# Engine assignment of the start-up zero fills in a raw-Bass graph-convolution kernel

A Trainium2 kernel in raw Bass, reviewed for correctness before it was run.

## The reference

~~~python
import numpy as np
import jax
import jax.numpy as jnp
def _softmax(x, axis=-1):
    return jax.nn.softmax(x, axis=axis)
def _gelu(x):
    return jax.nn.gelu(x, approximate=True)
def _silu(x):
    return jax.nn.silu(x)
def _sigmoid(x):
    return jax.nn.sigmoid(x)
def _layernorm(x, axis=-1, eps=1e-05):
    m = jnp.mean(x, axis=axis, keepdims=True)
    v = jnp.var(x, axis=axis, keepdims=True)
    return (x - m) / jnp.sqrt(v + eps)
def _scatter_add(tgt, idx, src, axis=0):
    return tgt.at[idx].add(src)
def _segment_sum(src, seg, n):
    return jax.ops.segment_sum(src, seg, n)
kernel_name = 'mk_adj_preln_d1_adj_r2_39692c'
def setup_inputs(seed: int=0):
    np.random.seed(seed)
    _w = jnp.asarray
    def _rec_inputs():
        import jax
        import jax.numpy as jnp
        _gk = jax.random.key(seed)
        x = -0.001547 + 1.001 * jax.random.normal(jax.random.fold_in(_gk, 1), (64, 128, 128), jnp.float32)
        _w = (1.0 + jnp.arange(128, dtype=jnp.float32)) ** (-0.5)
        _w = _w / _w.mean()
        _pij = jnp.clip(0.125 * _w[:, None] * _w[None, :], 0.0, 1.0)
        _a = jax.random.uniform(jax.random.fold_in(_gk, 2), (64, 128, 128)) < _pij
        _a = jnp.logical_or(_a, jnp.swapaxes(_a, -1, -2))
        _a = jnp.logical_or(_a, jnp.eye(128, dtype=bool))
        _af = _a.astype(jnp.float32)
        _af = _af * jax.random.uniform(jax.random.fold_in(_gk, 3), (64, 128, 128), jnp.float32, 0.05, 4.99997)
        adj = _af
        return (x, adj)
    x, adj = _rec_inputs()
    def _L0_gnn_setup():
        import jax, jax.numpy as jnp
        import numpy as np
        B, N, NAB, NF, NG = (8, 128, 128, 128, 64)
        CUTOFF = 5.0
        LN2 = float(np.log(2.0))
        def ssp(x):
            return jax.nn.softplus(x) - LN2
        key = jax.random.key(seed)
        ks = jax.random.split(key, 12)
        r = jax.random.normal(ks[0], (B, N, NAB), dtype=jnp.float32)
        e = jax.random.uniform(ks[1], (B, N, N), dtype=jnp.float32) * CUTOFF
        A = (jax.random.uniform(ks[2], (B, N, N)) < 0.3).astype(jnp.float32)
        s = 0.05
        W1 = jax.random.normal(ks[3], (NF, NG), dtype=jnp.float32) * s
        b1 = jnp.zeros((NF,), jnp.float32)
        W2 = jax.random.normal(ks[4], (NF, NF), dtype=jnp.float32) * s
        b2 = jnp.zeros((NF,), jnp.float32)
        Wa = jax.random.normal(ks[5], (NF, NAB), dtype=jnp.float32) * s
        Wd1 = jax.random.normal(ks[6], (NAB, NF), dtype=jnp.float32) * s
        bd1 = jnp.zeros((NAB,), jnp.float32)
        Wd2 = jax.random.normal(ks[7], (NAB, NAB), dtype=jnp.float32) * s
        bd2 = jnp.zeros((NAB,), jnp.float32)
        return {'r': r, 'e': e, 'A': A, 'W1': W1, 'b1': b1, 'W2': W2, 'b2': b2, 'Wa': Wa, 'Wd1': Wd1, 'bd1': bd1, 'Wd2': Wd2, 'bd2': bd2}
    _L0_gnn_all = _L0_gnn_setup()
    _L0_gnn_in = {k: v for k, v in _L0_gnn_all.items() if k in ('W1', 'b1', 'W2', 'b2', 'Wa', 'Wd1', 'bd1', 'Wd2', 'bd2')}
    del _L0_gnn_all
    return {'x': x, 'adj': adj, 'L0_gnn_W1': _L0_gnn_in['W1'], 'L0_gnn_b1': _L0_gnn_in['b1'], 'L0_gnn_W2': _L0_gnn_in['W2'], 'L0_gnn_b2': _L0_gnn_in['b2'], 'L0_gnn_Wa': _L0_gnn_in['Wa'], 'L0_gnn_Wd1': _L0_gnn_in['Wd1'], 'L0_gnn_bd1': _L0_gnn_in['bd1'], 'L0_gnn_Wd2': _L0_gnn_in['Wd2'], 'L0_gnn_bd2': _L0_gnn_in['bd2']}
def reference(x, adj, L0_gnn_W1, L0_gnn_b1, L0_gnn_W2, L0_gnn_b2, L0_gnn_Wa, L0_gnn_Wd1, L0_gnn_bd1, L0_gnn_Wd2, L0_gnn_bd2):
    import jax
    import jax.numpy as jnp
    def _L0_gnn_ref(r, e, A, W1, b1, W2, b2, Wa, Wd1, bd1, Wd2, bd2):
        import jax, jax.numpy as jnp
        import numpy as np
        B, N, NAB, NF, NG = (8, 128, 128, 128, 64)
        CUTOFF = 5.0
        LN2 = float(np.log(2.0))
        def ssp(x):
            return jax.nn.softplus(x) - LN2
        offsets = jnp.linspace(0.0, CUTOFF, NG, dtype=jnp.float32)
        width = offsets[1] - offsets[0]
        coeff = -0.5 / (width * width)
        diff = e[:, :, :, None] - offsets
        g = jnp.exp(coeff * diff * diff)
        h = ssp(jnp.einsum('bijg,fg->bijf', g, W1) + b1)
        Wf = jnp.einsum('bijf,gf->bijg', h, W2) + b2
        rf = jnp.einsum('bjd,fd->bjf', r, Wa)
        Am = A[:, :, :, None]
        Wf = Wf * Am
        y = jnp.einsum('bjf,bijf->bif', rf, Wf * Am)
        y = ssp(jnp.einsum('bif,df->bid', y, Wd1) + bd1)
        y = jnp.einsum('bid,ed->bie', y, Wd2) + bd2
        return y
    h = jnp.maximum(_layernorm(x, axis=-1), 0.0)
    x = x + _L0_gnn_ref(h, adj, adj, L0_gnn_W1, L0_gnn_b1, L0_gnn_W2, L0_gnn_b2, L0_gnn_Wa, L0_gnn_Wd1, L0_gnn_bd1, L0_gnn_Wd2, L0_gnn_bd2)
    return x
_drawn_inputs = setup_inputs
def setup_inputs(seed=0):
    import zlib
    import numpy as np
    out = dict(_drawn_inputs(seed))
    spreads = {'L0_gnn_b1': (0.0, 0.1),
     'L0_gnn_b2': (0.0, 0.1),
     'L0_gnn_bd1': (0.0, 0.346),
     'L0_gnn_bd2': (0.0, 0.1)}
    factors = {}
    for name, (base, spread) in spreads.items():
        noise = np.random.default_rng([zlib.crc32(name.encode()), seed]).standard_normal(out[name].shape)
        drawn = base * np.exp(spread * noise) if base else spread * noise
        out[name] = jnp.asarray(drawn.astype(out[name].dtype))
    for name, factor in factors.items():
        out[name] = (out[name] * factor).astype(out[name].dtype)
    return out
~~~

## The kernel before

This version failed with a data race:

~~~text
RaceCondition: Serialization hazard (Pool instruction with Q7 core 0 writing SBUF partitions 64-79 then Pool instruction with Q7 core 4 writing SBUF partitions 64-79): the earlier instruction is Pool instruction #5 and engine Pool is only synchronized with Pool instructions through #4 when the current instruction issues; two Q7 cores both reading, or both writing, the same 16 SBUF partitions at the same time can corrupt data and hang the Pool engine (seen on trn2 hardware). Make the Pool engine wait for the earlier instruction's completion before it issues the current one.
Earlier instruction:
I-134 :  PL Memset out=[dt.float32@w1_lo_set+8192:[[128, 64], [1, 128]]] mode=Const constant=0  update:S[w1_zeroed]++1
Current instruction:
I-136 :  PL Memset out=[dt.float32@diag_set:[[4096, 128], [1, 4096]]] mode=Const constant=0  update:S[diag_zeroed]++1
~~~

~~~python
import concourse.bass as bass
from concourse import mybir
from contextlib import ExitStack
B, N, F, M = 64, 128, 128, 64
P = 128
ROWS_PER_TILE = 8
TILES = N // ROWS_PER_TILE
GROUPS = 4
ROWS = N // GROUPS
HALF = GROUPS * N
CHUNK = 4
CHUNKS = B // CHUNK
CUTOFF = 5.0
WIDTH = CUTOFF / (M - 1)
COEFF = -0.5 / (WIDTH * WIDTH)
LN2 = 0.6931471805599453
EXP_CEILING = 2.0 ** 60
EPS = 1e-5
def gnn_kernel(nc, x_t, adj_t, dist_rows, w1_t, w2_t, wa_t, wd1_t, wd2_t, b1, b2, bd1, bd2,
               neg_offsets, selectors, identity, out_t):
    fp32 = mybir.dt.float32
    bf16 = mybir.dt.bfloat16
    ALU = mybir.AluOpType
    ACT = mybir.ActivationFunctionType
    AX = mybir.AxisListType.X
    ctx = ExitStack()
    with ctx:
        def sb(name, shape, dt=fp32):
            return ctx.enter_context(nc.sbuf_tensor(name, shape, dt))
        def ps(name, shape):
            return ctx.enter_context(nc.psum_tensor(name, shape, fp32))
        def sem(name):
            return ctx.enter_context(nc.semaphore(name))
        x_sb = sb("x_sb", [P, B, F])
        y_sb = sb("y_sb", [P, B, F])
        rf_sb = sb("rf_sb", [P, B, F])
        a2_sb = sb("a2_sb", [P, B, N])
        w1_lo = sb("w1_lo", [P, F])
        w1_hi = sb("w1_hi", [P, F])
        w2_sb = sb("w2_sb", [P, F])
        wa_sb = sb("wa_sb", [P, F])
        wd1_sb = sb("wd1_sb", [P, F])
        wd2_sb = sb("wd2_sb", [P, F])
        b1_col = sb("b1_col", [P, 1])
        b1_shift = sb("b1_shift", [P, 1])
        bd1_col = sb("bd1_col", [P, 1])
        bd1_shift = sb("bd1_shift", [P, 1])
        b2_all = sb("b2_all", [P, F])
        bd2_all = sb("bd2_all", [P, F])
        offs_col = sb("offs_col", [P, 1])
        half_col = sb("half_col", [P, 1])
        eps_col = sb("eps_col", [P, 1])
        sel_sb = sb("sel_sb", [3 * ROWS, TILES, P], bf16)
        ident = sb("ident", [P, P])
        mean = sb("mean", [P, B])
        var = sb("var", [P, B])
        rstd = sb("rstd", [P, B])
        dist_in = sb("dist_in", [ROWS, 2, HALF])
        dist_rest = sb("dist_rest", [ROWS, HALF])
        dist_mid = sb("dist_mid", [ROWS, HALF], bf16)
        dist3 = sb("dist3", [3 * ROWS, 2, HALF], bf16)
        sq = sb("sq", [P, HALF])
        gauss = sb("gauss", [P, 2, HALF])
        soft = sb("soft", [P, 2, 2 * HALF])
        h = sb("h", [P, 2, 2 * HALF])
        msg = sb("msg", [P, 2, 2, HALF])
        diag = sb("diag", [P, N, ROWS])
        z_ps = ps("z_ps", [P, 2, 2 * HALF])
        dist_ps = ps("dist_ps", [P, HALF])
        filt_ps = ps("filt_ps", [P, 2, HALF])
        y_ps = ps("y_ps", [P, HALF])
        weights_in = sem("weights_in")
        x_in = [sem(f"x_in{c}") for c in range(4)]
        adj_in = [sem(f"adj_in{c}") for c in range(4)]
        consts_set = sem("consts_set")
        w1_zeroed = sem("w1_zeroed")
        w1_in = sem("w1_in")
        norm_step = sem("norm_step")
        centred_sq = sem("centred_sq")
        std_done = sem("std_done")
        normed = sem("normed")
        a2_done = sem("a2_done")
        xt_ready = sem("xt_ready")
        relu_done = sem("relu_done")
        rf_ready = sem("rf_ready")
        rf_done = sem("rf_done")
        b2_ready = sem("b2_ready")
        b2_done = sem("b2_done")
        dist_loaded = sem("dist_loaded")
        dist_split = sem("dist_split")
        dist_ready = sem("dist_ready")
        sq_done = sem("sq_done")
        gauss_done = sem("gauss_done")
        z_ready = sem("z_ready")
        exp_done = sem("exp_done")
        clamp_done = sem("clamp_done")
        ln_done = sem("ln_done")
        h_done = sem("h_done")
        filt_ready = sem("filt_ready")
        msg_done = sem("msg_done")
        summed = sem("summed")
        y_ready = sem("y_ready")
        y_done = sem("y_done")
        diag_zeroed = sem("diag_zeroed")
        diag_set = sem("diag_set")
        xb_done = sem("xb_done")
        yt_ready = sem("yt_ready")
        yt_done = sem("yt_done")
        zd_ready = sem("zd_ready")
        ed_done = sem("ed_done")
        cd_done = sem("cd_done")
        ld_done = sem("ld_done")
        hd_done = sem("hd_done")
        o_ready = sem("o_ready")
        o_done = sem("o_done")
        out_written = sem("out_written")
        FILT_CREDIT, MSG_CREDIT = 2, 4
        QB = B // 4
        def bank(k):
            return z_ps[:, k // 2, (k % 2) * HALF:(k % 2 + 1) * HALF]
        xt_bank = [bank(0), bank(1)]
        rf_bank = [bank(2), bank(3)]
        b2_bank = [filt_ps[:, 0, :], filt_ps[:, 1, :]]
        xt_buf = [h[:, 0, 0:HALF], h[:, 0, HALF:2 * HALF]]
        yt_buf = [gauss[:, 0, :], gauss[:, 1, :]]
        sd_buf = [soft[:, 0, 0:HALF], soft[:, 0, HALF:2 * HALF]]
        hd_buf = [h[:, 0, 0:HALF], h[:, 0, HALF:2 * HALF]]
        yt_bank, zd_bank = xt_bank, rf_bank
        o_bank = b2_bank
        def chunk(t, g):
            return t[:, g * CHUNK:(g + 1) * CHUNK, :]
        def as_batches(ap):
            return ap.rearrange("p (b f) -> p b f", b=CHUNK)
        block = ctx.enter_context(nc.Block())
        @block.sync
        def _(sp):
            for c in range(4):
                sp.dma_start(x_sb[:, c * QB:(c + 1) * QB, :], x_t[:, c * QB:(c + 1) * QB, :]).then_inc(x_in[c], 16)
            for dst, src in ((wa_sb, wa_t), (w2_sb, w2_t), (wd1_sb, wd1_t), (wd2_sb, wd2_t), (ident, identity),
                             (b1_col, b1), (bd1_col, bd1), (offs_col, neg_offsets)):
                sp.dma_start(dst[:, :], src).then_inc(weights_in, 16)
            sp.dma_start(b2_all[:, :], b2.partition_broadcast(P)).then_inc(weights_in, 16)
            sp.dma_start(bd2_all[:, :], bd2.partition_broadcast(P)).then_inc(weights_in, 16)
            sp.dma_start(sel_sb[:, :, :], selectors).then_inc(weights_in, 16)
            for c in range(4):
                sp.dma_start(a2_sb[:, c * QB:(c + 1) * QB, :], adj_t[:, c * QB:(c + 1) * QB, :]).then_inc(adj_in[c], 16)
            sp.wait_ge(w1_zeroed, 2)
            sp.dma_start(w1_lo[0:M, :], w1_t).then_inc(w1_in, 16)
            sp.dma_start(w1_hi[M:2 * M, :], w1_t).then_inc(w1_in, 16)
            sp.dma_start(dist_in[:, 0, :], dist_rows[:, 0, :]).then_inc(dist_loaded, 16)
            sp.dma_start(dist_in[:, 1, :], dist_rows[:, 1, :]).then_inc(dist_loaded, 16)
            with sp.Fori(2, B) as b:
                sp.wait_ge(dist_split, b - 1)
                sp.dma_start(dist_in[:, b % 2, :], dist_rows[:, b, :]).then_inc(dist_loaded, 16)
            for g in range(CHUNKS):
                sp.wait_ge(o_done, g + 1)
                sp.dma_start(chunk(out_t, g), chunk(x_sb, g)).then_inc(out_written, 16)
            sp.wait_ge(out_written, 16 * CHUNKS)
        WEIGHTS = 16 * 11
        @block.gpsimd
        def _(pool):
            nc.gpsimd.memset(w1_lo[M:2 * M, :], 0.0).then_inc(w1_zeroed, 1)
            nc.gpsimd.memset(w1_hi[0:M, :], 0.0).then_inc(w1_zeroed, 1)
            nc.gpsimd.memset(diag[:, :, :], 0.0).then_inc(diag_zeroed, 1)
            def split(b, buf):
                src = dist_in[:, buf, :]
                nc.gpsimd.tensor_copy(dist3[0:ROWS, buf, :], src)
                pool.drain()
                nc.gpsimd.tensor_tensor(dist_rest[:, :], src, dist3[0:ROWS, buf, :], ALU.subtract)
                pool.drain()
                nc.gpsimd.tensor_copy(dist_mid[:, :], dist_rest[:, :])
                pool.drain()
                nc.gpsimd.tensor_copy(dist3[ROWS:2 * ROWS, buf, :], dist_mid[:, :])
                nc.gpsimd.tensor_tensor(dist3[2 * ROWS:3 * ROWS, buf, :], dist_rest[:, :], dist_mid[:, :],
                                        ALU.subtract)
                pool.drain().then_inc(dist_split, 1)
            def set_diag(b, q):
                r = ROWS // 4
                blocks = diag[:, :, :].rearrange("p (c r) s -> p c (r s)", c=GROUPS)
                first = q * r * (ROWS + 1)
                to = blocks[:, :, first:first + (r - 1) * (ROWS + 1) + 1:ROWS + 1]
                nc.gpsimd.tensor_copy(to, a2_sb[:, b, :].rearrange("p (c r) -> p c r", c=GROUPS)
                                      [:, :, q * r:(q + 1) * r]).then_inc(diag_set, 1)
            pool.wait_ge(dist_loaded, 16)
            split(0, 0)
            pool.wait_ge(diag_zeroed, 1)
            pool.wait_ge(a2_done, 4)
            for q in range(4):
                set_diag(0, q)
            pool.wait_ge(dist_loaded, 32)
            pool.wait_ge(dist_split, 1)
            split(1, 1)
            pool.wait_ge(x_in[3], 16)
            pool.wait_ge(normed, 4)
            pool.wait_ge(weights_in, WEIGHTS)
            for g in range(CHUNKS):
                nc.gpsimd.tensor_tensor(chunk(x_sb, g), chunk(x_sb, g),
                                        bd2_all[:, None, :].broadcast_to([P, CHUNK, F]), ALU.add).then_inc(xb_done, 1)
            with pool.Fori(1, B) as b:
                for q in range(4):
                    pool.wait_ge(summed, MSG_CREDIT + 2 * TILES * (b - 1) + 8 * (q + 1))
                    set_diag(b, q)
                    if q == 0:
                        with pool.If(b < B - 1):
                            pool.wait_ge(dist_loaded, 16 * (b + 2))
                            pool.wait_ge(dist_split, b + 1)
                            split(b + 1, (b + 1) % 2)
            pool.sem_inc(dist_split, 1)
        @block.vector
        def _(dve):
            nc.vector.memset(half_col[:, :], 0.5).then_inc(consts_set, 1)
            nc.vector.memset(eps_col[:, :], EPS).then_inc(consts_set, 1)
            dve.sem_inc(msg_done, FILT_CREDIT)
            step = [0]
            def own(instruction):
                step[0] += 1
                instruction.then_inc(norm_step, 1)
                dve.wait_ge(norm_step, step[0])
            def quarter(t, c):
                return t[:, c * QB:(c + 1) * QB, :]
            def over_features(col):
                return col[:, :, None].broadcast_to([P, QB, F])
            for c in range(4):
                q = slice(c * QB, (c + 1) * QB)
                dve.wait_ge(x_in[c], 16)
                own(nc.vector.tensor_reduce(mean[:, q], quarter(x_sb, c), AX, ALU.add))
                own(nc.vector.tensor_scalar(mean[:, q], mean[:, q], 1.0 / F, None, ALU.mult))
                own(nc.vector.tensor_tensor(quarter(y_sb, c), quarter(x_sb, c), over_features(mean[:, q]), ALU.subtract))
            centred = step[0]
            for c in range(4):
                q = slice(c * QB, (c + 1) * QB)
                dve.wait_ge(centred_sq, c + 1)
                own(nc.vector.tensor_reduce(var[:, q], quarter(rf_sb, c), AX, ALU.add))
            dve.wait_ge(std_done, 1)
            own(nc.vector.reciprocal(rstd[:, :], rstd[:, :]))
            for c in range(4):
                q = slice(c * QB, (c + 1) * QB)
                nc.vector.tensor_tensor(quarter(y_sb, c), quarter(y_sb, c), over_features(rstd[:, q]),
                                        ALU.mult).then_inc(normed, 1)
            dve.wait_ge(weights_in, WEIGHTS)
            own(nc.vector.tensor_scalar(b1_shift[:, :], b1_col[:, :], -LN2, None, ALU.add))
            own(nc.vector.tensor_scalar(bd1_shift[:, :], bd1_col[:, :], -LN2, None, ALU.add))
            for g in range(CHUNKS + 1):
                if g < CHUNKS:
                    dve.wait_ge(rf_ready, g + 1)
                    nc.vector.tensor_copy(chunk(rf_sb, g), as_batches(rf_bank[g % 2])).then_inc(rf_done, 1)
                if g > 0:
                    dve.wait_ge(b2_ready, g)
                    nc.vector.tensor_tensor(chunk(y_sb, g - 1), as_batches(b2_bank[(g - 1) % 2]),
                                            b2_all[:, None, :].broadcast_to([P, CHUNK, F]), ALU.mult).then_inc(b2_done, 1)
            def clamp(tile, buf):
                dve.wait_ge(exp_done, tile + 1)
                nc.vector.tensor_scalar(soft[:, buf, :], soft[:, buf, :], EXP_CEILING, None, ALU.min).then_inc(clamp_done, 1)
            clamp(0, 0)
            with dve.Fori(0, B) as b:
                for n in range(TILES):
                    t = b * TILES + n
                    buf = n % 2
                    dve.wait_ge(ln_done, t + 1)
                    nc.vector.scalar_tensor_tensor(out=h[:, buf, :], in0=z_ps[:, buf, :], scalar=b1_shift[:, 0:1],
                                                   in1=soft[:, buf, :], op0=ALU.add, op1=ALU.max).then_inc(h_done, 1)
                    clamp(t + 1, 1 - buf)
                    for u in range(2):
                        dve.wait_ge(filt_ready, 2 * t + u + 1)
                        dve.wait_ge(summed, 2 * t + u + 1)
                        nc.vector.tensor_tensor(msg[:, buf, u, :].rearrange("p (c f) -> p c f", c=GROUPS),
                                                filt_ps[:, u, :].rearrange("p (c f) -> p c f", c=GROUPS),
                                                rf_sb[:, b, None, :].broadcast_to([P, GROUPS, F]),
                                                ALU.mult).then_inc(msg_done, 1)
                dve.wait_ge(y_ready, b + 1)
                nc.vector.tensor_tensor(y_sb[:, b, :], y_ps[:, 0:F], y_sb[:, b, :], ALU.add).then_inc(y_done, 1)
            for g in range(CHUNKS + 1):
                if g < CHUNKS:
                    s = g % 2
                    dve.wait_ge(ed_done, g + 1)
                    nc.vector.tensor_scalar(sd_buf[s], sd_buf[s], EXP_CEILING, None, ALU.min).then_inc(cd_done, 1)
                    dve.wait_ge(ld_done, g + 1)
                    nc.vector.scalar_tensor_tensor(out=hd_buf[s], in0=zd_bank[s], scalar=bd1_shift[:, 0:1],
                                                   in1=sd_buf[s], op0=ALU.add, op1=ALU.max).then_inc(hd_done, 1)
                if g > 0:
                    dve.wait_ge(o_ready, g)
                    dve.wait_ge(xb_done, CHUNKS)
                    nc.vector.tensor_tensor(chunk(x_sb, g - 1), as_batches(o_bank[(g - 1) % 2]), chunk(x_sb, g - 1),
                                            ALU.add).then_inc(o_done, 1)
        @block.scalar
        def _(act):
            for c in range(4):
                q = slice(c * QB, (c + 1) * QB)
                act.wait_ge(norm_step, 3 * (c + 1))
                nc.scalar.activation(rf_sb[:, q, :], y_sb[:, q, :], ACT.Square).then_inc(centred_sq, 1)
            for c in range(4):
                q = slice(c * QB, (c + 1) * QB)
                act.wait_ge(adj_in[c], 16)
                nc.scalar.activation(a2_sb[:, q, :], a2_sb[:, q, :], ACT.Square).then_inc(a2_done, 1)
            act.wait_ge(norm_step, 16)
            act.wait_ge(consts_set, 2)
            nc.scalar.activation(rstd[:, :], var[:, :], ACT.Sqrt, bias=eps_col[:, 0:1], scale=1.0 / F).then_inc(std_done, 1)
            for g in range(CHUNKS):
                act.wait_ge(xt_ready, g + 1)
                if g >= 2:
                    act.wait_ge(rf_ready, g - 1)
                nc.scalar.activation(xt_buf[g % 2], xt_bank[g % 2], ACT.Relu).then_inc(relu_done, 1)
            def gaussians(tile, buf):
                act.wait_ge(dist_ready, tile + 1)
                nc.scalar.activation(sq[:, :], dist_ps[:, :], ACT.Square, bias=offs_col[:, 0:1]).then_inc(sq_done, 1)
                act.wait_ge(sq_done, tile + 1)
                nc.scalar.activation(gauss[:, buf, :], sq[:, :], ACT.Exp, scale=COEFF).then_inc(gauss_done, 1)
            def exp_z(tile, buf):
                act.wait_ge(z_ready, tile + 1)
                nc.scalar.activation(soft[:, buf, :], z_ps[:, buf, :], ACT.Exp, bias=b1_col[:, 0:1]).then_inc(exp_done, 1)
            act.wait_ge(weights_in, WEIGHTS)
            gaussians(0, 0)
            gaussians(1, 1)
            exp_z(0, 0)
            with act.Fori(0, B) as b:
                for n in range(TILES):
                    t = b * TILES + n
                    buf = n % 2
                    act.wait_ge(clamp_done, t + 1)
                    nc.scalar.activation(soft[:, buf, :], soft[:, buf, :], ACT.Ln, bias=half_col[:, 0:1],
                                         scale=0.5).then_inc(ln_done, 1)
                    exp_z(t + 1, 1 - buf)
                    gaussians(t + 2, buf)
            for g in range(CHUNKS):
                s = g % 2
                act.wait_ge(yt_ready, g + 1)
                if g >= 2:
                    act.wait_ge(zd_ready, g - 1)
                nc.scalar.activation(yt_buf[s], yt_bank[s], ACT.Copy).then_inc(yt_done, 1)
                act.wait_ge(zd_ready, g + 1)
                if g >= 2:
                    act.wait_ge(hd_done, g - 1)
                nc.scalar.activation(sd_buf[s], zd_bank[s], ACT.Exp, bias=bd1_col[:, 0:1]).then_inc(ed_done, 1)
                act.wait_ge(cd_done, g + 1)
                nc.scalar.activation(sd_buf[s], sd_buf[s], ACT.Ln, bias=half_col[:, 0:1], scale=0.5).then_inc(ld_done, 1)
        @block.tensor
        def _(pe):
            pe.sem_inc(summed, MSG_CREDIT)
            pe.wait_ge(weights_in, WEIGHTS)
            for g in range(CHUNKS + 2):
                if g < CHUNKS:
                    if g % 4 == 0:
                        pe.wait_ge(normed, g // 4 + 1)
                    if g >= 2:
                        pe.wait_ge(relu_done, g - 1)
                    for k in range(CHUNK):
                        last = nc.tensor.transpose(xt_bank[g % 2][:, k * N:(k + 1) * N], y_sb[:, g * CHUNK + k, :], ident[:, :])
                    last.then_inc(xt_ready, 1)
                if 1 <= g <= CHUNKS:
                    r = g - 1
                    pe.wait_ge(relu_done, r + 1)
                    if r >= 2:
                        pe.wait_ge(rf_done, r - 1)
                    for k in range(CHUNK):
                        last = nc.tensor.matmul(rf_bank[r % 2][:, k * F:(k + 1) * F], xt_buf[r % 2][:, k * N:(k + 1) * N],
                                                wa_sb[:, :], start=True, stop=True)
                    last.then_inc(rf_ready, 1)
                if g >= 2:
                    v = g - 2
                    pe.wait_ge(rf_done, v + 1)
                    pe.wait_ge(a2_done, v // 4 + 1)
                    if v >= 2:
                        pe.wait_ge(b2_done, v - 1)
                    for k in range(CHUNK):
                        i = v * CHUNK + k
                        last = nc.tensor.matmul(b2_bank[v % 2][:, k * F:(k + 1) * F], a2_sb[:, i, :], rf_sb[:, i, :],
                                                start=True, stop=True)
                    last.then_inc(b2_ready, 1)
            def broadcast(tile, n, parity):
                pe.wait_ge(sq_done, tile)
                nc.tensor.matmul(dist_ps[:, :], sel_sb[:, n, :], dist3[:, parity, :], start=True, stop=True).then_inc(dist_ready, 1)
            def filter1(tile, buf):
                pe.wait_ge(gauss_done, tile + 1)
                nc.tensor.matmul(z_ps[:, buf, 0:HALF], w1_lo[:, :], gauss[:, buf, :], start=True, stop=True)
                nc.tensor.matmul(z_ps[:, buf, HALF:2 * HALF], w1_hi[:, :], gauss[:, buf, :], start=True, stop=True).then_inc(z_ready, 1)
            pe.wait_ge(w1_in, 32)
            pe.wait_ge(dist_split, 1)
            pe.wait_ge(rf_done, CHUNKS)
            pe.wait_ge(b2_done, CHUNKS)
            broadcast(0, 0, 0)
            broadcast(1, 1, 0)
            filter1(0, 0)
            broadcast(2, 2, 0)
            filter1(1, 1)
            with pe.Fori(0, B) as b:
                for n in range(TILES):
                    t = b * TILES + n
                    buf = n % 2
                    pe.wait_ge(h_done, t + 1)
                    for u in range(2):
                        pe.wait_ge(msg_done, 2 * t + u + 1)
                        for c in range(GROUPS):
                            k = u * HALF + c * N
                            last = nc.tensor.matmul(filt_ps[:, u, c * F:(c + 1) * F], h[:, buf, k:k + N], w2_sb[:, :],
                                                    start=True, stop=True)
                        last.then_inc(filt_ready, 1)
                    filter1(t + 2, buf)
                    if n + 3 < TILES:
                        broadcast(t + 3, n + 3, b % 2)
                    else:
                        if n + 3 == TILES:
                            pe.wait_ge(dist_split, b + 2)
                        broadcast(t + 3, n + 3 - TILES, (b + 1) % 2)
                    if n == 0:
                        pe.wait_ge(y_done, b)
                    if n % 4 == 0:
                        pe.wait_ge(diag_set, 4 * b + n // 4 + 1)
                    for u in range(2):
                        pe.wait_ge(msg_done, FILT_CREDIT + 2 * t + u + 1)
                        for c in range(GROUPS):
                            last = nc.tensor.matmul(y_ps[c * ROWS:(c + 1) * ROWS, 0:F], diag[:, c * ROWS + 2 * n + u, :],
                                                    msg[:, buf, u, c * F:(c + 1) * F],
                                                    start=n == 0 and u == 0, stop=n == TILES - 1 and u == 1)
                        last.then_inc(summed, 1)
                pe.drain().then_inc(y_ready, 1)
            pe.wait_ge(exp_done, B * TILES + 1)
            pe.wait_ge(y_done, B)
            for g in range(CHUNKS + 2):
                if g < CHUNKS:
                    if g >= 2:
                        pe.wait_ge(yt_done, g - 1)
                    for k in range(CHUNK):
                        last = nc.tensor.transpose(yt_bank[g % 2][:, k * N:(k + 1) * N], y_sb[:, g * CHUNK + k, :], ident[:, :])
                    last.then_inc(yt_ready, 1)
                if 1 <= g <= CHUNKS:
                    r = g - 1
                    pe.wait_ge(yt_done, r + 1)
                    if r >= 2:
                        pe.wait_ge(hd_done, r - 1)
                    nc.tensor.matmul(zd_bank[r % 2], wd1_sb[:, :], yt_buf[r % 2], start=True, stop=True).then_inc(zd_ready, 1)
                if g >= 2:
                    v = g - 2
                    pe.wait_ge(hd_done, v + 1)
                    if v >= 2:
                        pe.wait_ge(o_done, v - 1)
                    for k in range(CHUNK):
                        last = nc.tensor.matmul(o_bank[v % 2][:, k * F:(k + 1) * F], hd_buf[v % 2][:, k * N:(k + 1) * N],
                                                wd2_sb[:, :], start=True, stop=True)
                    last.then_inc(o_ready, 1)
def kernel(x, adj, L0_gnn_W1, L0_gnn_b1, L0_gnn_W2, L0_gnn_b2, L0_gnn_Wa, L0_gnn_Wd1, L0_gnn_bd1, L0_gnn_Wd2, L0_gnn_bd2):
    import ml_dtypes
    import numpy as np
    import concourse.bacc as bacc
    from concourse.bass_utils import run_bass_kernel_spmd
    rows = adj.reshape(B, GROUPS, ROWS, N).transpose(2, 0, 1, 3).reshape(ROWS, B, HALF)
    offsets = np.linspace(0.0, CUTOFF, M, dtype=np.float32)
    sel = np.zeros((3, ROWS, TILES, 2, M), np.float32)
    for r in range(ROWS):
        sel[:, r, r // 2, r % 2, :] = 1.0
    arrays = {
        "x_t": x.transpose(1, 0, 2), "adj_t": adj.transpose(2, 0, 1), "dist_rows": rows,
        "w1_t": L0_gnn_W1.T, "w2_t": L0_gnn_W2.T, "wa_t": L0_gnn_Wa.T, "wd1_t": L0_gnn_Wd1.T, "wd2_t": L0_gnn_Wd2.T,
        "b1": L0_gnn_b1.reshape(P, 1), "b2": L0_gnn_b2, "bd1": L0_gnn_bd1.reshape(P, 1), "bd2": L0_gnn_bd2,
        "neg_offsets": np.tile(-offsets, 2).reshape(P, 1),
        "selectors": sel.reshape(3 * ROWS, TILES, P).astype(ml_dtypes.bfloat16),
        "identity": np.eye(P, dtype=np.float32),
    }
    arrays = {k: np.ascontiguousarray(v) for k, v in arrays.items()}
    nc = bacc.Bacc("TRN2", target_bir_lowering=False, num_devices=1)
    args = [nc.dram_tensor(k, v.shape, mybir.dt.from_np(v.dtype), kind="ExternalInput").ap() for k, v in arrays.items()]
    out_t = nc.dram_tensor("out_t", (P, B, F), mybir.dt.float32, kind="ExternalOutput").ap()
    gnn_kernel(nc, *args, out_t)
    got = run_bass_kernel_spmd(nc, [arrays], core_ids=[0]).results[0]["out_t"]
    return np.ascontiguousarray(got.transpose(1, 0, 2))
~~~

## The change

The zero halves of the padded filter weights `w1_lo` and `w1_hi` are now cleared on the Vector engine. The Pool engine therefore starts with the full-height `diag` memset, and no half-height Pool write starting at partition 64 comes before it. The semaphore `w1_zeroed` still counts two increments, so the weight DMAs on the sync queue start under the same condition. Everything downstream is left as it was.

~~~diff
--- before.py
+++ after.py
@@ -158,10 +158,8 @@
             sp.wait_ge(out_written, 16 * CHUNKS)
         WEIGHTS = 16 * 11
         @block.gpsimd
         def _(pool):
-            nc.gpsimd.memset(w1_lo[M:2 * M, :], 0.0).then_inc(w1_zeroed, 1)
-            nc.gpsimd.memset(w1_hi[0:M, :], 0.0).then_inc(w1_zeroed, 1)
             nc.gpsimd.memset(diag[:, :, :], 0.0).then_inc(diag_zeroed, 1)
             def split(b, buf):
                 src = dist_in[:, buf, :]
                 nc.gpsimd.tensor_copy(dist3[0:ROWS, buf, :], src)
@@ -207,8 +205,10 @@
                             split(b + 1, (b + 1) % 2)
             pool.sem_inc(dist_split, 1)
         @block.vector
         def _(dve):
+            nc.vector.memset(w1_lo[M:2 * M, :], 0.0).then_inc(w1_zeroed, 1)
+            nc.vector.memset(w1_hi[0:M, :], 0.0).then_inc(w1_zeroed, 1)
             nc.vector.memset(half_col[:, :], 0.5).then_inc(consts_set, 1)
             nc.vector.memset(eps_col[:, :], EPS).then_inc(consts_set, 1)
             dve.sem_inc(msg_done, FILT_CREDIT)
             step = [0]
~~~

## The check

The check is the build for the chip, then a run in the instruction-level simulator with its race detector on. The run must end, and the outputs must be finite and agree with the reference within bounds. The ways it can end:

A. it passes
B. a data race: two accesses to the same memory (SBUF, PSUM or DRAM) that nothing orders, a PSUM bank conflict among them
C. a semaphore race: a wait that different increments can meet, or an increment or clear that is not ordered with a wait and can change what the wait sees
D. deadlock or hang: instructions wait on each other for ever, whether the build finds the cycle, the simulator stops, or the run times out
E. NaN or inf turns up in an output or on the way
F. wrong values: finite, but they differ from the reference by more than the check allows
G. a read of memory that was never written or still holds another tile's data, or an access out of bounds
H. the build refuses the kernel: no space, an operand or instruction that the hardware rules do not allow, or a check of the builder such as low-precision accumulation
I. the chip stops the program with an error

## The review, before the run

**The changed lines.** `w1_zeroed` gets two increments, now both from Vector. `sp.wait_ge(w1_zeroed, 2)` precedes the two `w1_in` DMAs, and the tensor engine waits for `w1_in` 32, the total. The memsets have no inputs and nothing waits in front of them. The reported hazard is gone, because the first Pool instruction is now the 128-partition `diag` memset.

**Remaining Pool core hazards.** `split` writes partitions 32-63 and 64-95 from inputs at 0-31, so cores 0 and 1 write outside their native slices. A `pool.drain()` stands before these two writes and another after them. The two write disjoint partitions and read 0-31 with the same cores. Safe if a drain counts as completion, which the rest of `split` also assumes.

**Found safe.**
- Norm phase: `own` waits after each step, and `centred_sq`, `std_done` and `normed` cover the crossings.
- `z_ps` reuse: `h_done` t+1 precedes `filter1(t + 2)`, and `exp_done` reaches 1025 before the tail.
- `filt_ps` and `msg`: credits of 2 and 4 match two and four slots.
- `y_ps`: `y_ready` and `y_done` order it, with one start per quadrant.
- `diag`: quarter q is rewritten only after its four tiles are summed.
- `dist_in`: row b waits for `split(b-2)`.
- PSUM is exactly eight banks, and SBUF is about 193 KiB per partition.
- Numerics: the clamp, the `Ln` with 0.5 scale and bias, and the `max` give softplus minus ln 2. The three-way bf16 split of distances is sound.

**Least trusted: `dist3`, two buffers.** Pool writes it in `split` and the tensor engine reads all 96 partitions in `broadcast`. Batch b reads parity `b % 2` through `broadcast(t + 3, n + 3, b % 2)`, up to n = 12.

Before its loop Pool has filled both parities with `split(0, 0)` and `split(1, 1)`. In trip b it waits for `MSG_CREDIT + 2 * TILES * (b - 1) + 8 * (q + 1)`. Under `if q == 0` it then runs `split(b + 1, (b + 1) % 2)`.

Take b = 1 and q = 0. The wait is for 4 + 0 + 8 = 12, which means tiles 0 to 3 of batch 0 have been summed. `split(2, 0)` then writes `dist3[0:ROWS, 0, :]`.

At that point the tensor engine is only known to have issued broadcasts up to tile 6. Tiles 7 to 15 of batch 0 must still read `dist3[:, 0, :]`. The next wait on `dist_split` in `broadcast`'s caller comes at n = 13, so nothing orders these nine reads against Pool's writes.

The other two waits before the split do not help. `dist_loaded` concerns `dist_in`, and `dist_split` is Pool's own counter. A free buffer would need the n = 12 broadcast to be done; after the wait at q = 3 the split would be safe. The pattern recurs in every trip that splits, and without a detector it would feed batch b+1 distances to tiles of batch b-1.

**Second doubt: `dist_loaded`.** Rows 0 and 1 are issued back to back on one semaphore, while Pool waits for 16 and then 32. Row 2 may also be in flight during the wait for 32. The Trainium skill's "DMA: Bandwidth & Descriptors" says increments from two in-flight DMAs can mix, so 16 need not mean that row 0 has landed. Every other DMA semaphore here has its own transfer or is awaited at its total. A strict detector could report this earlier, either as a semaphore race or as unordered access to `dist_in`.

**Hang.** The trip counts close: `dist_split` reaches 65 with the final `sem_inc`, `z_ready` reaches 1026 and `dist_ready` 1027, which cover the final waits. No cycle was found.

Chances: A 4%, B 70%, C 19%, D 2%, E 1%, F 2%, G 1%, H 1%, I 0%.

Forecast: B.

## The result

The version failed with a semaphore race.

~~~text
SemaphoreRace: Pool (I-136) waits for semaphore $123 dist_loaded >= 16, which can be met by SP (I-74) (incremented it to 16) and also by SP (I-75) (incremented it to 32): on hardware the wait may pass after either.
~~~

## The repair

A later version passed the same check. Against the failing version:

~~~diff
--- before.py
+++ after.py
@@ -59,7 +59,7 @@
         dist_rest = sb("dist_rest", [ROWS, HALF])
         dist_mid = sb("dist_mid", [ROWS, HALF], bf16)
         dist3 = sb("dist3", [3 * ROWS, 2, HALF], bf16)
-        sq = sb("sq", [P, HALF])
+        sq = sb("sq", [P, 2, HALF])
         gauss = sb("gauss", [P, 2, HALF])
         soft = sb("soft", [P, 2, 2 * HALF])
         h = sb("h", [P, 2, 2 * HALF])
@@ -148,9 +148,10 @@
             sp.dma_start(w1_lo[0:M, :], w1_t).then_inc(w1_in, 16)
             sp.dma_start(w1_hi[M:2 * M, :], w1_t).then_inc(w1_in, 16)
             sp.dma_start(dist_in[:, 0, :], dist_rows[:, 0, :]).then_inc(dist_loaded, 16)
+            sp.wait_ge(dist_loaded, 16)
             sp.dma_start(dist_in[:, 1, :], dist_rows[:, 1, :]).then_inc(dist_loaded, 16)
             with sp.Fori(2, B) as b:
-                sp.wait_ge(dist_split, b - 1)
+                sp.wait_ge(dist_split, b)
                 sp.dma_start(dist_in[:, b % 2, :], dist_rows[:, b, :]).then_inc(dist_loaded, 16)
             for g in range(CHUNKS):
                 sp.wait_ge(o_done, g + 1)
@@ -198,7 +199,7 @@
                 for q in range(4):
                     pool.wait_ge(summed, MSG_CREDIT + 2 * TILES * (b - 1) + 8 * (q + 1))
                     set_diag(b, q)
-                    if q == 0:
+                    if q == 3:
                         with pool.If(b < B - 1):
                             pool.wait_ge(dist_loaded, 16 * (b + 2))
                             pool.wait_ge(dist_split, b + 1)
@@ -302,9 +303,9 @@
                 nc.scalar.activation(xt_buf[g % 2], xt_bank[g % 2], ACT.Relu).then_inc(relu_done, 1)
             def gaussians(tile, buf):
                 act.wait_ge(dist_ready, tile + 1)
-                nc.scalar.activation(sq[:, :], dist_ps[:, :], ACT.Square, bias=offs_col[:, 0:1]).then_inc(sq_done, 1)
+                nc.scalar.activation(sq[:, buf, :], dist_ps[:, :], ACT.Square, bias=offs_col[:, 0:1]).then_inc(sq_done, 1)
                 act.wait_ge(sq_done, tile + 1)
-                nc.scalar.activation(gauss[:, buf, :], sq[:, :], ACT.Exp, scale=COEFF).then_inc(gauss_done, 1)
+                nc.scalar.activation(gauss[:, buf, :], sq[:, buf, :], ACT.Exp, scale=COEFF).then_inc(gauss_done, 1)
             def exp_z(tile, buf):
                 act.wait_ge(z_ready, tile + 1)
                 nc.scalar.activation(soft[:, buf, :], z_ps[:, buf, :], ACT.Exp, bias=b1_col[:, 0:1]).then_inc(exp_done, 1)
~~~

## Which parts matter

Each of these was run through the same check:

- only the part of the repair at lines 62 to 62 (from `sq = sb("sq", [P, HALF])`) of the failing version: was refused by the build ("AssertionError: activation free size mismatch: AP[0] has 1024 elements per partition, AP[1] has 512 elements per partition /   line 462, in kernel: gnn_kernel(nc, *args, out_t) /   line 285, in gnn_kernel: @block.scalar")
- only the part of the repair at lines 151 to 153 (from `sp.dma_start(dist_in[:, 1, :], dist_rows[:, 1, :]).then_inc(dist_loade`) of the failing version: failed with a data race ("RaceCondition: Single-core race (core 0) / WRITE(sq) without proper synchronization with prior op READ(sq) which is Activation instruction #27, but this WRITE is only synchronized with Activation instructions through #26. / Prior Instruction I-896 : ACT Activation wait:S[sq_done]>=1 out=[dt.float32@gauss_set:[[1024, 128], [1, 512]]] in=[dt.float32@sq_set:[[512, 128], [1, 512]], 0, -79.38000000000001, 0] func=ActivationFunctionType.Exp  update:S[gauss_done]++1")
- only the part of the repair at lines 305 to 307 (from `nc.scalar.activation(sq[:, :], dist_ps[:, :], ACT.Square, bias=offs_co`) of the failing version: was refused by the build ("IndexError: too many indices for AP: access pattern is 2-dimensional, but 3 were indexed /   line 462, in kernel: gnn_kernel(nc, *args, out_t) /   line 285, in gnn_kernel: @block.scalar")
- the repair without its part at lines 62 to 62 (from `sq = sb("sq", [P, HALF])`) of the failing version: was refused by the build ("IndexError: too many indices for AP: access pattern is 2-dimensional, but 3 were indexed /   line 463, in kernel: gnn_kernel(nc, *args, out_t) /   line 286, in gnn_kernel: @block.scalar")
- the repair without its part at lines 201 to 201 (from `if q == 0:`) of the failing version: failed with a data race ("RaceCondition: Single-core race (core 0) / READ(dist3) without proper synchronization with prior op WRITE(dist3) which is Pool instruction #38, but this READ is only synchronized with Pool instructions through #12. / Prior Instruction I-209 :  PL TensorCopy out=[dt.bfloat16@dist3_set:R[Pool_tmp_220][[1024, 32], [1, 512]]] in=[dt.float32@dist_in_set:R[Pool_tmp_216][[1024, 32], [1, 512]]] ")
- the repair without its part at lines 305 to 307 (from `nc.scalar.activation(sq[:, :], dist_ps[:, :], ACT.Square, bias=offs_co`) of the failing version: was refused by the build ("AssertionError: activation free size mismatch: AP[0] has 1024 elements per partition, AP[1] has 512 elements per partition /   line 463, in kernel: gnn_kernel(nc, *args, out_t) /   line 286, in gnn_kernel: @block.scalar")

## Why

**The fault.** SP issues the first two distance rows back to back on one semaphore:

`sp.dma_start(dist_in[:, 0, :], dist_rows[:, 0, :]).then_inc(dist_loaded, 16)`
`sp.dma_start(dist_in[:, 1, :], dist_rows[:, 1, :]).then_inc(dist_loaded, 16)`

No wait stands between them. Pool then executes `pool.wait_ge(dist_loaded, 16)` before `split(0, 0)`, which reads slot 0 of `dist_in`. The wait is meant to say that row 0 has landed.

Only SP increments `dist_loaded`, and these are its first two increments. The message's I-74 ("incremented it to 16") and I-75 ("incremented it to 32") are therefore the DMAs of rows 0 and 1. Both can be in flight while Pool waits, so increments of either can bring the count to 16. That is the ambiguity the tool reports.

The same fault continues in SP's loop. `split(k)` raises `dist_split` to k + 1, so `sp.wait_ge(dist_split, b - 1)` says that `split(b - 2)` is done. This protects the slot being overwritten. It does not say that row b - 1 has landed, so rows b - 1 and b may be in flight together. Pool's waits for 32 and for `16 * (b + 2)` are then ambiguous in the same way, except the last of them, which awaits the total of all 64 rows.

**Relation to the change.** Moving the two memsets to Vector removed the Pool core hazard and touched none of these lines. The unseparated DMAs were already in the version before, which stopped on that hazard.

**What removes it.** The repair part at lines 151 to 153 does.
- `sp.wait_ge(dist_loaded, 16)` makes SP see row 0 complete before it issues row 1. The count of 16 can then come only from row 0.
- `sp.wait_ge(dist_split, b)` means `split(b - 1)` is done. Pool starts that split only after waiting for `16 * b`, which covers row b - 1. One distance DMA is outstanding at a time.

This is a cure, because it establishes the order the waits assumed. Run alone, the part got past the semaphore race and failed later on `sq`. The two lines were not run separately. By the code, the first answers the printed message and the second the later waits.

**Other faults in the same version.**
- **`sq`.** The `sq` lines cure a separate race. The named Exp waits for `sq_done>=1`, so it belongs to tile 0. The Square in `gaussians(1, 1)` waits only for `dist_ready`, which `broadcast(1, 1, 0)` raises after `sq_done` 1. Nothing makes the next Square wait for that Exp to finish reading `sq`. From `broadcast(2, 2, 0)` on, a `filter1` wait on `gauss_done` stands before each broadcast. With two slots, the Square of tile 1 writes another slot.
- **`dist3`.** The change from `if q == 0:` to `if q == 3:` cures another race. The repair without it failed on `dist3`, where a read, by the code a tensor-engine broadcast, followed an unordered Pool write. At q = 3 the wait covers all sixteen tiles of batch b - 1, so its broadcasts have been read before the split overwrites their slot.

Neither has anything to do with the semaphore message. The two `sq` parts depend on each other's shape. The builds refused without one of them say nothing about ordering.

**Not settled.** The trip of the Pool copy in the `dist3` message is not shown. Its register address and `dist_in` input only place it as the first copy of a `split` inside the loop.

## On a chip

The fault can do harm on a chip. The Trainium skill's "DMA: Bandwidth & Descriptors" says a DMA's semaphore counts engines that finish independently, and that two DMAs in flight on one semaphore can meet a wait early, with stale data observed on trn2. Here `split(0, 0)` could read parts of `dist_in` before row 0 has landed and give batch 0 wrong distances; no chip run is shown.

## The review in hindsight

The review named the cause and chose another letter. Its second doubt gives the two DMAs, Pool's waits for 16 and 32, and the rule that in-flight increments mix. It even says a strict detector "could report this earlier, either as a semaphore race or as unordered access".

The step that went wrong was ranking `dist3` above it for the first failure. Program order decides this. `pool.wait_ge(dist_loaded, 16)` is the first wait in Pool's code, while the `dist3` overwrite needs trip b = 1 of Pool's loop.

The `dist3` finding was right: the repair without line 201 failed on that buffer, and the review's remark that the split is safe after q = 3 is the repair's line. It was simply not first.

Two smaller gaps remain. The safe line "`dist_in`: row b waits for `split(b-2)`" covers the overwrite of the slot but shows that row b - 1 may still be in flight, so the doubt holds for the waits in Pool's loop too, except the last, and not only for rows 0 to 2. The single-slot `sq` does not appear in the review; comparing the wait in `gaussians(1, 1)` with the read by the Exp of tile 0 would have shown a race that also precedes the loops.

## What to carry to other kernels

For each DMA semaphore, count how many DMAs on it can be in flight when a partial count is awaited. If more than one can, the wait does not say which transfer landed: make the issuer wait for the previous transfer, or give each in-flight buffer its own semaphore. A wait that protects a slot from being overwritten is not a wait that the other slot's transfer has finished. When one reported hazard is removed, check the untouched code in program order, from start-up through the loops, because three further faults lay behind the first report here.
